# A change to a kernel

A Trainium2 kernel in raw Bass. Each change is traced through the code before it is run; then its result is given, and at the end why.

## The inputs

From the reference program:

~~~python
kernel_name = 'mk_audio_tower_d1_tok_audfeat1024_r4_a0508b'
~~~

The reference program's inputs, by name, type and shape:

~~~text
x: float32 [64, 125, 256]
L0_tok_Wd: float32 [512, 512]
L0_tok_bd: float32 [512]
L0_tok_Wp: float32 [256, 512]
L0_tok_bp: float32 [256]
L0_tok_gamma: float32 [256]
L0_tok_beta: float32 [256]
L0_attn_Wq: float32 [256, 256]
L0_attn_Wk: float32 [256, 256]
L0_attn_Wv: float32 [256, 256]
L0_attn_Wo: float32 [256, 256]
L0_attn_W_down_kv: float32 [256, 64]
L0_attn_W_up_k: float32 [64, 256]
L0_attn_W_up_v: float32 [64, 256]
L0_ffn_W1: float32 [4, 256, 1024]
L0_ffn_b1: float32 [4, 1024]
L0_ffn_W2: float32 [4, 1024, 256]
L0_ffn_b2: float32 [4, 256]
L0_ffn_Wu: float32 [256, 1]
L0_ffn_bu: float32 [1]
~~~

## The kernel

This version passes the check below. Parts that the changes do not touch are left out, as marked.

~~~python
from contextlib import ExitStack
import concourse.bass as bass
from concourse import mybir
F32 = mybir.dt.float32
F32R = mybir.dt.float32r
ALU = mybir.AluOpType
ACT = mybir.ActivationFunctionType
AX = mybir.AxisListType
P = 128
CLIPS, FRAMES, D = 64, 125, 256
S = FRAMES // 2
HALF = 64
TILES = CLIPS // 2
ROWS = 2 * S
F2D = 2 * D
HEADS, DH, LAT = 16, 16, 64
QUADS, HPQ = 4, 4
FF, EXPERTS = 1024, 4
KD, KF, KT = D // P, F2D // P, FF // P
CHUNKS, TPC = 8, TILES // 8
CW = TPC * ROWS
# ... lines 22 to 26 left out
WCOLS = KD * FF
PREP = 2 * WCOLS // CHUNKS
def build(nc, x, Wd, bd, Wp, bp, gamma, beta, Wq, Wk, Wv, Wo, Wdown, Wupk, Wupv,
          W1, b1, W2, b2, Wu, bu, c_ident, c_decay, c_headmask, c_gate, out):
    ctx = ExitStack()
    with ctx:
        def sem(name):
            return ctx.enter_context(nc.semaphore(name))
        def sb(name, shape, dt=F32, stack=None):
            return (stack or ctx).enter_context(nc.sbuf_tensor(name, shape, dt))
        x2_hi = sb("x2_hi", [P, KD, TILES * ROWS], F32R)
        x2_lo = sb("x2_lo", [P, KD, TILES * ROWS], F32R)
        resid = sb("resid", [P, TILES, D])
# ... lines 40 to 46 stand in the diff
        u_den = sb("u_den", [P, TPC])
# ... lines 48 to 54 stand in the diff
        psum = ctx.enter_context(nc.psum_tensor("psum", [P, 8, 512], F32))
        scratch = resid[:, :, :].rearrange("p t d -> p (t d)")
        used = [0]
        def stage(cols):
            used[0] += cols
            return scratch[:, used[0] - cols:used[0]]
        wd_raw = stage(KF * F2D).rearrange("p (a b) -> p a b", a=KF)
        wp_raw = stage(KD * F2D).rearrange("p (a b) -> p a b", a=KD)
        wk_raw = stage(KD * D)
        wv_raw = stage(KD * D)
# ... lines 65 to 71 stand in the diff
        pa = ExitStack()
        wdT_hi = sb("wdT_hi", [P, KF, F2D], F32R, pa)
        wdT_lo = sb("wdT_lo", [P, KF, F2D], F32R, pa)
        wpT_hi = sb("wpT_hi", [P, KF, D], F32R, pa)
# ... lines 76 to 78 left out
        wkvd = sb("wkvd", [P, KD, LAT], stack=pa)
# ... lines 80 to 84 left out
        wu_b = sb("wu_b", [P, D], stack=pa)
        decay = sb("decay", [P, S], stack=pa)
        headmask = sb("headmask", [P, HPQ], stack=pa)
        neg_half = sb("neg_half", [P, 1], stack=pa)
# ... lines 89 to 96 stand in the diff
        y_ve = sb("y_ve", [P, 1], stack=pa)
        y_rstd = sb("y_rstd", [P, 1], stack=pa)
# ... lines 99 to 107 left out
        xnT = sb("xnT", [P, KD, P], stack=pa)
# ... lines 109 to 112 left out
        v_bd = sb("v_bd", [P, HEADS // 2, 2, 2, DH], stack=pa)
# ... lines 114 to 116 left out
        probs = sb("probs", [P, HEADS, HALF], stack=pa)
        pT = sb("pT", [P, HEADS // 2, P], stack=pa)
        o_sb = sb("o_sb", [P, HEADS, DH], stack=pa)
        oT = sb("oT", [P, KD, P], stack=pa)
        xn2 = sb("xn2", [P, D], stack=pa)
        logit_terms = sb("logit_terms", [P, D], stack=pa)
        pa.close()
        pb = ExitStack()
# ... lines 125 to 153 stand in the diff
        x_loaded = sem("x_loaded")
        x_turned, xT_hi_ok, xT_lo_ok, hid_sum = sem("x_turned"), sem("xT_hi_ok"), sem("xT_lo_ok"), sem("hid_sum")
        hid_ok, hid_turned, hidT_hi_ok, hidT_lo_ok = sem("hid_ok"), sem("hid_turned"), sem("hidT_hi_ok"), sem("hidT_lo_ok")
        y_sum, y_st_ok, y_mv_ok, y_ve_ok, y_rstd_ok = (sem(s) for s in ("y_sum", "y_st_ok", "y_mv_ok", "y_ve_ok", "y_rstd_ok"))
        y_normed, y_scaled, h0_ok = sem("y_normed"), sem("y_scaled"), sem("h0_ok")
        h0_st_ok, h0_mv_ok, h0_ve_ok, h0_rstd_ok = sem("h0_st_ok"), sem("h0_mv_ok"), sem("h0_ve_ok"), sem("h0_rstd_ok")
        xn_ok, xn_turned, xnT_ok, q_sum = sem("xn_ok"), sem("xn_turned"), sem("xnT_ok"), sem("q_sum")
        lat_ok, q_ok, k_sum, k_cp_ok, k_exp_ok = (sem(s) for s in ("lat_ok", "q_ok", "k_sum", "k_cp_ok", "k_exp_ok"))
        v_sum, v_ok, lat_sum = sem("v_sum"), sem("v_ok"), sem("lat_sum")
        sc_sum, sc_clipped, sc_decayed, max_ok, sc_shifted = (sem(s) for s in ("sc_sum", "sc_clipped", "sc_decayed", "max_ok", "sc_shifted"))
        probs_ok, sum_ok, inv_ok, p_turned, pT_ok = (sem(s) for s in ("probs_ok", "sum_ok", "inv_ok", "p_turned", "pT_ok"))
        pv_sum, o_ok, o_turned, oT_ok, at_sum = (sem(s) for s in ("pv_sum", "o_ok", "o_turned", "oT_ok", "at_sum"))
        h1_ok, h1_st_ok, h1_mv_ok, h1_ve_ok, h1_rstd_ok = (sem(s) for s in ("h1_ok", "h1_st_ok", "h1_mv_ok", "h1_ve_ok", "h1_rstd_ok"))
# ... lines 167 to 175 stand in the diff
            if isinstance(n, int):
                count = min(n + more, TILES) * each
                if count > 0:
                    eng.wait_ge(s, count)
            else:
# ... lines 181 to 186 stand in the diff
                    step(m, j, TPC * m + j)
            with eng.Fori(PEELED, CHUNKS) as m:
                for j in range(TPC):
                    step(m, j, m * TPC + j)
            for j in range(LAST_LAG):
                step(CHUNKS, j, TILES + j)
        def ffn_in_window(m):
            return not isinstance(m, int) or m >= 2
        def older(m, age):
            return not isinstance(m, int) or m >= age
# ... lines 197 to 203 stand in the diff
        def _(sp):
            for t in range(2):
                sp.dma_start(wd_raw[:, 2 * t:2 * t + 2, :], Wd.rearrange("(a p) f -> p a f", p=P)[:, 2 * t:2 * t + 2, :]).then_inc(ld_tok, 16)
            sp.dma_start(ident[:, :], c_ident).then_inc(ld_small, 16)
            sp.dma_start(wp_raw, Wp.rearrange("(a p) f -> p a f", p=P)).then_inc(ld_tok, 16)
            sp.wait_ge(zeroed, 1)
            def load_x(n):
                if not runs(n, 0):
                    return
                wait(sp, x_turned, n)
                for half in range(2):
                    rows = x[bass.ds(2 * n + half, 1), 0:2 * S, :].rearrange("a (t j) d -> (a t) (j d)", j=2)
                    for a, b in ((0, 48), (48, S)):
                        sp.dma_start(x_sb[HALF * half + a:HALF * half + b, :], rows[a:b, :]).then_inc(x_loaded, 16)
            load_x(0)
            for row in (0, 32):
                sp.dma_start(bias_raw[row:row + 1, 0:F2D], bd.rearrange("(a d) -> a d", a=1)).then_inc(ld_bias, 16)
                sp.dma_start(bias_raw[row:row + 1, F2D:], bp.rearrange("(a d) -> a d", a=1)).then_inc(ld_bias, 16)
            for src, dst in ((Wk, wk_raw), (Wv, wv_raw), (Wdown, wdown), (Wq, wq), (Wo, wo)):
                d = dst if len(dst.shape) == 3 else dst.rearrange("p (a b) -> p a b", a=KD)
# ... lines 224 to 231 stand in the diff
            sp.dma_start(neg_bu[:, :], bu.partition_broadcast(P)).then_inc(ld_small, 16)
# ... lines 233 to 238 stand in the diff
                    return
                load_x(n)
                if isinstance(n, int) and n == 1:
                    sp.wait_ge(we0_lo, 1)
                    sp.dma_start(we_raw0.rearrange("p (k f) -> p k f", k=KT), W2[0].rearrange("(k p) f -> p k f", p=P)).then_inc(ld_we0, 16)
            steps(sp, step)
            sp.wait_ge(y_sum, TILES)
            for e in range(1, EXPERTS):
                if e > 1:
                    sp.wait_ge(we_lo_ok, CHUNKS * (e - 1))
# ... lines 249 to 255 stand in the diff
                        r = resid[:, bass.ds(TPC * c + j, 1), :].rearrange("p t d -> p (t d)")
                        for a, b in ((0, 48), (48, S)):
                            sp.dma_start(o[a:b, :], r[HALF * half + a:HALF * half + b, :]).then_inc(stored, 16)
            sp.wait_ge(stored, 16 * 4 * TILES)
        @block.gpsimd
        def _(pool):
# ... lines 262 to 264 left out
            nc.gpsimd.memset(neg_half[:, :], -0.5).then_inc(zeroed, 1)
            nc.gpsimd.memset(eps[:, :], LN_EPS).then_inc(zeroed, 1)
# ... lines 267 to 274 stand in the diff
                wait(pool, ve_ok, n, 1)
                nc.gpsimd.tensor_tensor(r[:, :], ve[:, :], neg_half[:, :], ALU.pow).then_inc(r_ok, 1)
            def pause():
                nc.gpsimd.tensor_tensor(tick[:, :], eps[:, :], eps[:, :], ALU.add)
            def step(m, j, n):
                if runs(n, 1):
# ... lines 281 to 283 left out
                    nc.gpsimd.tensor_tensor(h, h, gamma_b[:, :], ALU.mult).then_inc(y_scaled, 1)
# ... lines 285 to 293 left out
                if runs(n, 1):
                    wait(pool, k_cp_ok, n - 1, 1)
                    wait(pool, sc_sum, n - 1)
                    nc.gpsimd.tensor_tensor(
# ... lines 298 to 300 left out
                        ALU.mult).then_inc(k_exp_ok, 1)
                if isinstance(n, int) and n < 2:
                    part = slice(n * WCOLS, (n + 1) * WCOLS)
                    pool.wait_ge(we0_hi, n + 1)
# ... lines 305 to 310 stand in the diff
                    pool.wait_ge(we_hi_ok, c + (CHUNKS * (e - 1) + 1))
                    nc.gpsimd.tensor_tensor(we_lo[e % 2][:, part], we_raw[:, part],
                                            we_hi[e % 2][:, part].bitcast(F32), ALU.subtract).then_inc(we_lo_ok, 1)
        @block.scalar
        def _(act):
            for k in range(N_SPLIT):
                act.wait_ge(setup_pe, k + 1)
                if k < KF:
                    dst = wdT_hi[:, k, :]
                else:
                    dst = wpT_hi[:, 2 * (k - KF):2 * (k - KF) + 2, :].rearrange("p a d -> p (a d)")
                nc.scalar.activation(dst, psum[:, k, :], ACT.Copy).then_inc(setup_hi, 1)
            act.wait_ge(zeroed, 8)
            act.wait_ge(ld_bias, 64)
# ... lines 325 to 350 stand in the diff
            def step(m, j, n):
                if runs(n, 3):
                    wait(act, p_turned, n - 3, 1)
                    wait(act, pv_sum, n - 3)
# ... lines 355 to 357 left out
                    last.then_inc(pT_ok, 1)
                if runs(n, 0):
                    wait(act, x_turned, n, 1)
                    wait(act, y_sum, n)
                    nc.scalar.activation(xT_hi[:, :, :], ps_xT, ACT.Copy).then_inc(xT_hi_ok, 1)
# ... lines 363 to 380 stand in the diff
                if runs(n, 2):
                    wait(act, v_sum, n - 2, 1)
                    wait(act, pv_sum, n - 2)
                    pv = ps_v.rearrange("p (h e d) -> p h e d", h=HEADS // 2, e=2)
                    for clip in range(2):
                        for par in range(2):
                            last = nc.scalar.activation(
# ... lines 388 to 395 stand in the diff
                    nc.scalar.activation(xnT[:, :, :].rearrange("p k c -> p (k c)"), ps_xnT, ACT.Copy).then_inc(xnT_ok, 1)
                if runs(n, 3):
# ... lines 398 to 405 stand in the diff
                    wait(act, k_sum, n - 1)
                    nc.scalar.activation(latT[:, :], ps_lat, ACT.Copy).then_inc(lat_ok, 1)
# ... lines 408 to 428 left out
            act.wait_ge(at_sum, TILES)
            act.wait_ge(xn2_turned, TILES)
            act.wait_ge(g_exp, CHUNKS)
            act.wait_ge(w_ok, CHUNKS)
            def split_next(e, c):
                part = bass.ds(PREP * c, PREP)
                act.wait_ge(ld_we, 32 * (e + 1))
                if e:
                    act.wait_ge(f2_sum, KT * CHUNKS * e)
                nc.scalar.activation(we_hi[(e + 1) % 2][:, part], we_raw[:, part], ACT.Copy).then_inc(we_hi_ok, 1)
# ... lines 439 to 450 stand in the diff
            for k in range(N_SPLIT):
                dve.wait_ge(setup_hi, k + 1)
                if k < KF:
                    dst, hi = wdT_lo[:, k, :], wdT_hi[:, k, :]
                else:
                    two = slice(2 * (k - KF), 2 * (k - KF) + 2)
                    dst = wpT_lo[:, two, :].rearrange("p a d -> p (a d)")
                    hi = wpT_hi[:, two, :].rearrange("p a d -> p (a d)")
                nc.vector.tensor_tensor(dst, psum[:, k, :], hi.bitcast(F32), ALU.subtract).then_inc(setup_lo, 1)
            dve.wait_ge(ld_att, 5 * 16)
            nc.vector.tensor_tensor(wkv[:, :, :].rearrange("p a b -> p (a b)"), wk_raw, wv_raw, ALU.add).then_inc(wkv_sum, 1)
# ... lines 462 to 464 left out
            bias_lo = k_exp[:, :, :, :].rearrange("p c h k -> p (c h k)")[32:33, 0:F2D + D]
            nc.vector.tensor_copy(hi32, bias_raw[32:33, :]).then_inc(bias_done, 1)
            dve.wait_ge(bias_done, 1)
# ... lines 468 to 483 stand in the diff
                dve.wait_ge(g_step, c * 3 + 2)
                nc.vector.reciprocal(u[:, :], u_den[:, :]).then_inc(g_step, 1)
                dve.wait_ge(g_step, c * 3 + 3)
                for e in range(EXPERTS):
# ... lines 488 to 491 left out
                nc.vector.tensor_tensor(w_gate[:, :, bass.ds(c * TPC, TPC)], w_step[:, :, :],
                                        u[:, :].unsqueeze(1).broadcast_to([P, EXPERTS, TPC]), ALU.mult).then_inc(w_ok, 1)
            def step(m, j, n):
                if runs(n, 1):
                    wait(dve, y_rstd_ok, n - 1, 1)
                    if isinstance(n, int) and n == 1:
                        dve.wait_ge(setup_hi, N_SPLIT + 3)
# ... lines 499 to 504 stand in the diff
                    wait(dve, xT_hi_ok, n, 1)
                    nc.vector.tensor_tensor(xT_lo[:, :, :], ps_xT, xT_hi[:, :, :].bitcast(F32), ALU.subtract).then_inc(xT_lo_ok, 1)
                if runs(n, 4):
# ... lines 508 to 519 stand in the diff
                                            ALU.max, ALU.min).then_inc(sc_clipped, 1)
                if runs(n, 1):
                    wait(dve, h0_ok, n - 1, 1)
                if runs(n, 2):
                    wait(dve, sc_clipped, n - 2, 1)
                    nc.vector.tensor_tensor(ps_sc_h, ps_sc_h,
                                            decay[:, :].unsqueeze(1).unsqueeze(1).broadcast_to([P, 2, 2 * HPQ, S]),
                                            ALU.mult).then_inc(sc_decayed, 1)
                if runs(n, 1):
                    nc.vector.bn_stats(h0_stats[:, :], tile_rows(n - 1)).then_inc(h0_st_ok, 1)
# ... lines 530 to 537 left out
                if runs(n, 2):
# ... lines 539 to 542 left out
                    nc.vector.tensor_tensor(
                        probs[:, :, 0:S].rearrange("p (b h) k -> p b h k", b=2), ps_sc_h,
# ... lines 545 to 551 stand in the diff
                    nc.vector.tensor_tensor(
                        x2_lo[:, :, cols].rearrange("p k (b t) -> p k b t", b=2),
                        ps_x2T.rearrange("p (k b t) -> p k b t", k=KD, b=2)[:, :, :, 0:S],
                        x2_hi[:, :, cols].rearrange("p k (b t) -> p k b t", b=2).bitcast(F32),
                        ALU.subtract).then_inc(x2_lo_ok, 1)
                if runs(n, 3):
                    wait(dve, pv_sum, n - 3, 1)
                    wait(dve, inv_ok, n - 3, 1)
                    wait(dve, o_turned, n - 3)
                    for clip in range(2):
                        rows = slice(HALF * clip, HALF * (clip + 1))
                        last = nc.vector.tensor_tensor(
# ... lines 564 to 566 left out
                    last.then_inc(o_ok, 1)
                if runs(n, 1):
                    wait(dve, h0_rstd_ok, n - 1, 1)
# ... lines 570 to 586 stand in the diff
                if runs(n, 0):
# ... lines 588 to 595 left out
                if runs(n, 3):
                    wait(dve, at_sum, n - 3, 1)
                    nc.vector.tensor_tensor(tile_rows(n - 3), ps_at, tile_rows(n - 3), ALU.add).then_inc(h1_ok, 1)
            steps(dve, step)
# ... lines 600 to 620 stand in the diff
                last.then_inc(setup_pe, 1)
            for k2 in range(KF // 2):
                for i in range(2):
                    for d in range(KD):
                        k = 2 * k2 + i
                        last = nc.tensor.transpose(psum[:, KF + k2, (KD * i + d) * P:(KD * i + d + 1) * P],
# ... lines 627 to 638 stand in the diff
                    last = nc.tensor.matmul(psum[:, 7, 128 + i * LAT:128 + (i + 1) * LAT], wkvT[:, j, i * P:(i + 1) * P],
                                            wdown[:, j, :], start=(j == 0), stop=(j == KD - 1))
            last.then_inc(setup_pe, 1)
            pe.wait_ge(setup_lo, N_SPLIT)
            pe.wait_ge(setup_hi, N_SPLIT + 3)
            pe.wait_ge(bias_h, 1)
            pe.wait_ge(bias_done, 3)
            pe.wait_ge(ld_up, 32)
            def split_product(dst, lhs_hi, lhs_lo, rhs_hi, rhs_lo, first, last):
                nc.tensor.matmul(dst, lhs_hi, rhs_hi, start=first, stop=False)
                nc.tensor.matmul(dst, lhs_hi, rhs_lo, start=False, stop=False)
                return nc.tensor.matmul(dst, lhs_lo, rhs_hi, start=False, stop=last)
            def first_layer(e, g, c, f, bank, free):
                if not isinstance(free, int) or free > 0:
                    pe.wait_ge(h_lo_ok, free)
                w_hi = we_hi[e % 2][:, 0:WCOLS].rearrange("p (k f) -> p k f", k=KD)
                w_lo = we_lo[e % 2][:, 0:WCOLS].rearrange("p (k f) -> p k f", k=KD)
                cols, feats = bass.ds(c * CW, CW), slice(f * P, (f + 1) * P)
                for k in range(KD):
# ... lines 658 to 682 stand in the diff
                    last.then_inc(p_turned, 1)
                if runs(n, 0):
                    wait(pe, x_loaded, n, 1, 64)
                    wait(pe, q_ok, n - 1)
                    for k in range(KF):
                        last = nc.tensor.transpose(ps_xT[:, k, :], x_sb[:, k * P:(k + 1) * P], ident[:, :])
# ... lines 689 to 700 stand in the diff
                    if runs(n, 3):
                        wait(pe, pT_ok, n - 3, 1)
# ... lines 703 to 706 left out
                if runs(n, 0):
# ... lines 708 to 710 left out
                    for k in range(KF):
                        last = split_product(ps_h, xT_hi[:, k, :], xT_lo[:, k, :], wdT_hi[:, k, :], wdT_lo[:, k, :],
                                             False, k == KF - 1)
# ... lines 714 to 730 stand in the diff
                        wait(pe, xT_lo_ok, n, 1)
# ... lines 732 to 750 stand in the diff
                        wait(pe, x2_lo_ok, n - 4, 1)
                    elif runs(n, 0):
                        wait(pe, xT_lo_ok, n, 1)
                    for k in range(KD):
                        last = nc.tensor.transpose(ps_xnT[:, k * P:(k + 1) * P], xn[:, k * P:(k + 1) * P], ident[:, :])
# ... lines 756 to 763 stand in the diff
                    last.then_inc(o_turned, 1)
                if runs(n, 0):
                    wait(pe, hidT_lo_ok, n, 1)
                    nc.tensor.matmul(ps_y, ones[:, :], bias2[:, F2D:], start=True, stop=False)
                    for k in range(KF):
# ... lines 769 to 822 stand in the diff
_OUT = (CLIPS, S, D)
# ... lines 824 to 848 left out
~~~

## The check

Each version is built for the chip and then run in the instruction-level simulator with its race detector on. The run must end, and the outputs must be finite and agree with the reference within bounds. A version can fail by a data race, a semaphore race, a deadlock, NaN or inf, wrong values, a read of memory that it has not written, or a refusal by the build. The simulator fills memory that was never written with NaN and refuses most reads of bytes that still belong to an earlier tile.

## Change 1, to the kernel above

~~~diff
--- before.py
+++ after.py
@@ -40,7 +40,8 @@
         we_hi = [sb("we_hi0", [P, 2 * WCOLS], F32R)]
         we_lo = [sb("we_lo0", [P, 2 * WCOLS], F32R)]
         ident = sb("ident_sb", [P, P])
-        b12T = sb("b12T", [P, EXPERTS * KT + EXPERTS * KD])
+        b1T = sb("b1T", [P, EXPERTS * KT])
+        b2_b = sb("b2_b", [P, EXPERTS, D])
         gate = sb("gate", [P, 2 * EXPERTS])
         logit = sb("logit", [P, TPC])
         u_exp = sb("u_exp", [P, TPC])
@@ -48,7 +49,6 @@
         u = sb("u", [P, TPC])
         w_step = sb("w_step", [P, EXPERTS, TPC])
         neg_bu = sb("neg_bu", [P, 1])
-        y_sb = sb("y_sb", [P, KD, 2 * TPC, HALF])
         eps = sb("eps", [P, 1])
         tick = sb("tick", [P, 1])
         w_gate = sb("w_gate", [P, EXPERTS, TILES])
@@ -65,7 +65,7 @@
         wkv = stage(KD * D).rearrange("p (a b) -> p a b", a=KD)
         wkvT = stage(KD * D).rearrange("p (a b) -> p a b", a=KD)
         wdown = stage(KD * LAT).rearrange("p (a b) -> p a b", a=KD)
-        b12_raw = stage(P)
+        b1_raw = stage(P)
         we_raw0 = stage(WCOLS)
         bias_raw = stage(F2D + D)
         assert used[0] <= TILES * D
@@ -89,8 +89,8 @@
         x_sb = sb("x_sb", [P, F2D], stack=pa)
         xT_hi = sb("xT_hi", [P, KF, P], F32R, pa)
         xT_lo = sb("xT_lo", [P, KF, P], F32R, pa)
-        ha_hi = sb("ha_hi", [P, CW], F32R, pa)
-        ha_lo = sb("ha_lo", [P, CW], F32R, pa)
+        ha_hi = sb("ha_hi", [P, 2 * TPC, HALF], F32R, pa)
+        ha_lo = sb("ha_lo", [P, 2 * TPC, HALF], F32R, pa)
         hid = sb("hid", [P, F2D], stack=pa)
         y_stats = sb("y_stats", [P, 6], stack=pa)
         y_mv = sb("y_mv", [P, 2], stack=pa)
@@ -125,29 +125,28 @@
         we_raw = sb("we_raw", [P, 2 * WCOLS], stack=pb)
         we_hi.append(sb("we_hi1", [P, 2 * WCOLS], F32R, pb))
         we_lo.append(sb("we_lo1", [P, 2 * WCOLS], F32R, pb))
-        h_hi = sb("h_hi", [P, 4, CW], F32R, pb)
-        h_lo = sb("h_lo", [P, 4, CW], F32R, pb)
+        h_hi = sb("h_hi", [P, 4, 2 * TPC, HALF], F32R, pb)
+        h_lo = sb("h_lo", [P, 4, 2 * TPC, HALF], F32R, pb)
         pb.close()
         bk_f, bk_y, bk_s, bk_h, bk_x, bk_o = (0, 5, 6), 1, 3, 5, 6, 7
         ps_xT = psum[:, bk_x, :].rearrange("p (k c) -> p k c", k=KF)
         ps_x2T = psum[:, bk_x, 0:KD * P]
         ps_xnT = psum[:, bk_x, 0:KD * P]
         ps_q = psum[:, bk_x, 0:KD * P].rearrange("p (m c) -> p m c", m=KD)
-        ps_lat = psum[0:LAT, bk_o, 0:P]
+        ps_lat = psum[0:LAT, bk_s, 0:P]
         ps_sc = psum[:, bk_s:bk_s + 2, 0:2 * HPQ * S]
         ps_sc_h = ps_sc.rearrange("p b (h k) -> p b h k", k=S)
         ps_pT = psum[:, bk_s:bk_s + 2, :]
         ps_h = psum[:, bk_h, :]
         ps_hT = psum[:, bk_h, :].rearrange("p (k c) -> p k c", k=KF)
         ps_y = psum[:, bk_h, 0:D]
-        ps_v = psum[:, bk_o, 0:D]
+        ps_v = psum[:, bk_s + 1, 0:D]
         ps_at = psum[:, bk_o, 0:D]
         ps_oT = psum[:, bk_o, 0:KD * P]
-        ps_ye = psum[:, bk_o, 0:D]
         ps_k = psum[:, bk_o, 0:KD * P].rearrange("p (m c) -> p m c", m=KD)
         ps_pv = psum[:, bk_o, :].rearrange("p (h b e d) -> p h b e d", h=HEADS // 2, b=2, e=2)
-        ps_yeT = psum[:, bk_s:bk_s + 2, :].rearrange("p b (j d) -> p (b j) d", j=2)
-        ld_tok, ld_att, ld_small, ld_b12, ld_up = (sem(s) for s in ("ld_tok", "ld_att", "ld_small", "ld_b12", "ld_up"))
+        ps_e = psum[:, bk_y:bk_y + 2, :].rearrange("p b (j d) -> p (b j) d", j=2)
+        ld_tok, ld_att, ld_small, ld_b1, ld_up = (sem(s) for s in ("ld_tok", "ld_att", "ld_small", "ld_b1", "ld_up"))
         ld_bias, ld_we0, ld_we = sem("ld_bias"), sem("ld_we0"), sem("ld_we")
         zeroed, wkv_sum, setup_pe, setup_hi, setup_lo = (sem(s) for s in ("zeroed", "wkv_sum", "setup_pe", "setup_hi", "setup_lo"))
         bias_h, bias_done, we0_hi, we0_lo = sem("bias_h"), sem("bias_done"), sem("we0_hi"), sem("we0_lo")
@@ -167,9 +166,10 @@
         xn2_ok, xn2_turned, x2_hi_ok, x2_lo_ok, logit_ok = (sem(s) for s in ("xn2_ok", "xn2_turned", "x2_hi_ok", "x2_lo_ok", "logit_ok"))
         g_exp, g_step, w_ok = sem("g_exp"), sem("g_step"), sem("w_ok")
         f1_sum, h_ok, h_hi_ok, h_lo_ok, f2_sum = (sem(s) for s in ("f1_sum", "h_ok", "h_hi_ok", "h_lo_ok", "f2_sum"))
-        y_pad, ye_ok, ye_turned, acc_ok = sem("y_pad"), sem("ye_ok"), sem("ye_turned"), sem("acc_ok")
+        h_pad, y_added, b2_added = sem("h_pad"), sem("y_added"), sem("b2_added")
         we_hi_ok, we_lo_ok, stored = sem("we_hi_ok"), sem("we_lo_ok"), sem("stored")
         N_SPLIT = KF + KF // 2
+        N_SMALL = 9
         def runs(n, lag):
             return not isinstance(n, int) or 0 <= n - lag < TILES
         def wait(eng, s, n, more=0, each=1):
@@ -181,6 +181,8 @@
                 eng.wait_ge(s, (n + more) * each)
         def tile_rows(t):
             return resid[:, bass.ds(t, 1), :].rearrange("p t d -> p (t d)")
+        def clips_of(bank):
+            return psum[:, bank, 0:CW].rearrange("p (b t) -> p b t", t=S)
         def steps(eng, step):
             for m in range(PEELED):
                 for j in range(TPC):
@@ -197,7 +199,8 @@
         def chunks(eng, chunk):
             chunk(0, CHUNKS - 1)
             for e in range(1, EXPERTS):
-                with eng.Fori(0, CHUNKS) as c:
+                chunk(e, 0)
+                with eng.Fori(1, CHUNKS) as c:
                     chunk(e, c)
         block = ctx.enter_context(nc.Block())
         @block.sync
@@ -224,8 +227,7 @@
                 sp.dma_start(d[:, :, :], src.rearrange("(a p) f -> p a f", p=P)).then_inc(ld_att, 16)
             sp.dma_start(wup[:, 0:D], Wupk).then_inc(ld_up, 16)
             sp.dma_start(wup[:, D:], Wupv).then_inc(ld_up, 16)
-            sp.dma_start(b12_raw[0:EXPERTS * KT, :], b1.rearrange("e (f p) -> (e f) p", p=P)).then_inc(ld_b12, 16)
-            sp.dma_start(b12_raw[EXPERTS * KT:EXPERTS * (KT + KD), :], b2.rearrange("e (f p) -> (e f) p", p=P)).then_inc(ld_b12, 16)
+            sp.dma_start(b1_raw[0:EXPERTS * KT, :], b1.rearrange("e (f p) -> (e f) p", p=P)).then_inc(ld_b1, 16)
             sp.dma_start(gamma_b[:, :], gamma.partition_broadcast(P)).then_inc(ld_small, 16)
             sp.dma_start(beta_b[:, :], beta.partition_broadcast(P)).then_inc(ld_small, 16)
             sp.dma_start(wu_b[:, :], Wu.rearrange("d o -> (d o)").partition_broadcast(P)).then_inc(ld_small, 16)
@@ -233,6 +235,7 @@
             sp.dma_start(decay[:, :], c_decay).then_inc(ld_small, 16)
             sp.dma_start(headmask[:, :], c_headmask).then_inc(ld_small, 16)
             sp.dma_start(gate[:, :], c_gate).then_inc(ld_small, 16)
+            sp.dma_start(b2_b[:, :, :].rearrange("p e d -> p (e d)"), b2.rearrange("e d -> (e d)").partition_broadcast(P)).then_inc(ld_small, 16)
             sp.dma_start(we_raw0.rearrange("p (k f) -> p k f", k=KD), W1[0].rearrange("(k p) f -> p k f", p=P)).then_inc(ld_we0, 16)
             def step(m, j, n):
                 if isinstance(n, int) and n == 0:
@@ -249,7 +252,8 @@
                 sp.dma_start(we_raw[:, 0:WCOLS].rearrange("p (k f) -> p k f", k=KD), W1[e].rearrange("(k p) f -> p k f", p=P)).then_inc(ld_we, 16)
                 sp.dma_start(we_raw[:, WCOLS:].rearrange("p (k f) -> p k f", k=KT), W2[e].rearrange("(k p) f -> p k f", p=P)).then_inc(ld_we, 16)
             with sp.Fori(0, CHUNKS) as c:
-                sp.wait_ge(acc_ok, c * TPC + TPC * ((EXPERTS - 1) * CHUNKS + 1))
+                sp.wait_ge(y_added, c * TPC + TPC * ((EXPERTS - 1) * CHUNKS + 1))
+                sp.wait_ge(b2_added, c * TPC + TPC * ((EXPERTS - 1) * CHUNKS + 1))
                 for half in range(2):
                     for j in range(TPC):
                         o = out[bass.ds(2 * TPC * c + (2 * j + half), 1), :, :].rearrange("a t d -> (a t) d")
@@ -267,8 +271,9 @@
             nc.gpsimd.memset(probs[:, :, :], 0.0).then_inc(zeroed, 1)
             nc.gpsimd.memset(q_bd[:, :, :], 0.0).then_inc(zeroed, 1)
             nc.gpsimd.memset(v_bd[:, :, :, :, :], 0.0).then_inc(zeroed, 1)
-            nc.gpsimd.memset(y_sb[:, :, :, :], 0.0).then_inc(y_pad, 1)
-            pool.wait_ge(ld_small, 8 * 16)
+            for ha in (ha_hi, ha_lo):
+                nc.gpsimd.memset(ha[:, :, S:].bitcast(F32), 0.0).then_inc(h_pad, 1)
+            pool.wait_ge(ld_small, N_SMALL * 16)
             def rstd(n, mv, mv_ok, ve, ve_ok, r, r_ok):
                 wait(pool, mv_ok, n, 1)
                 nc.gpsimd.tensor_tensor(ve[:, :], mv[:, 1:2], eps[:, :], ALU.add).then_inc(ve_ok, 1)
@@ -305,6 +310,9 @@
                     nc.gpsimd.tensor_tensor(we_lo[0][:, part], we_raw0, we_hi[0][:, part].bitcast(F32),
                                             ALU.subtract).then_inc(we0_lo, 1)
             steps(pool, step)
+            pool.wait_ge(at_sum, TILES)
+            for h in (h_hi, h_lo):
+                nc.gpsimd.memset(h[:, :, :, S:].bitcast(F32), 0.0).then_inc(h_pad, 1)
             for e in range(1, EXPERTS):
                 with pool.Fori(0, CHUNKS) as c:
                     part = bass.ds(PREP * c, PREP)
@@ -325,26 +333,18 @@
             nc.scalar.activation(bias2[0:1, :], bias_raw[0:1, :], ACT.Copy).then_inc(bias_h, 1)
             act.wait_ge(setup_pe, N_SPLIT + 1)
             nc.scalar.activation(wkvT[:, :, :].rearrange("p a b -> p (a b)"), psum[:, 6, :], ACT.Copy).then_inc(setup_hi, 1)
-            nc.scalar.activation(b12T[:, :], psum[:, 7, 0:EXPERTS * (KT + KD)], ACT.Copy).then_inc(setup_hi, 1)
+            nc.scalar.activation(b1T[:, :], psum[:, 7, 0:EXPERTS * KT], ACT.Copy).then_inc(setup_hi, 1)
             act.wait_ge(setup_pe, N_SPLIT + 2)
             nc.scalar.activation(wkvd[:, :, :].rearrange("p a b -> p (a b)"), psum[:, 7, 128:128 + KD * LAT], ACT.Copy).then_inc(setup_hi, 1)
-            def hidden(e, g, f, bank, hi, used):
+            def hidden_relu(e, g, f, bank):
                 act.wait_ge(f1_sum, g * KT + (f + 1))
                 nc.scalar.activation(psum[:, bank, 0:CW], psum[:, bank, 0:CW], ACT.Relu,
-                                     bias=b12T[:, e * KT + f:e * KT + f + 1]).then_inc(h_ok, 1)
+                                     bias=b1T[:, e * KT + f:e * KT + f + 1]).then_inc(h_ok, 1)
+            def hidden_hi(g, f, bank, hi, used):
                 act.wait_ge(h_ok, g * KT + (f + 1))
                 if not isinstance(used, int) or used > 0:
                     act.wait_ge(f2_sum, used)
-                nc.scalar.activation(hi, psum[:, bank, 0:CW], ACT.Copy).then_inc(h_hi_ok, 1)
-            def expert_out(e, g):
-                act.wait_ge(f2_sum, g * KT + KT)
-                if not isinstance(g, int) or g > 0:
-                    act.wait_ge(ye_turned, g * TPC)
-                for d in range(KD):
-                    col = EXPERTS * KT + e * KD + d
-                    nc.scalar.activation(y_sb[:, d, :, 0:S],
-                                         psum[:, bk_y + d, 0:CW].rearrange("p (b t) -> p b t", t=S), ACT.Identity,
-                                         bias=b12T[:, col:col + 1]).then_inc(ye_ok, 1)
+                nc.scalar.activation(hi[:, :, 0:S], clips_of(bank), ACT.Copy).then_inc(h_hi_ok, 1)
             def gate_exp(c):
                 act.wait_ge(logit_ok, c * TPC + TPC)
                 nc.scalar.activation(u_exp[:, :], logit[:, :], ACT.Exp, bias=neg_bu[:, 0:1], scale=-1.0).then_inc(g_exp, 1)
@@ -363,18 +363,24 @@
                 if j == 0 and older(m, 2):
                     gate_exp(m - 2)
                 if ffn_in_window(m):
-                    hidden(0, m - 2, 2 * j, bk_f[0], ha_hi[:, :], (m - 2) * KT + 2 * j)
+                    hidden_relu(0, m - 2, 2 * j, bk_f[0])
+                    hidden_hi(m - 2, 2 * j, bk_f[0], ha_hi, (m - 2) * KT + 2 * j)
                 if runs(n, 0):
                     wait(act, hid_sum, n, 1)
                     wait(act, hid_turned, n)
                     nc.scalar.activation(hid[:, :], ps_h, ACT.Tanh).then_inc(hid_ok, 1)
                 if ffn_in_window(m):
-                    hidden(0, m - 2, 2 * j + 1, bk_f[0], ha_hi[:, :], (m - 2) * KT + (2 * j + 1))
+                    hidden_relu(0, m - 2, 2 * j + 1, bk_f[0])
                 if runs(n, 4):
                     wait(act, xn2_turned, n - 4, 1)
                     nc.scalar.activation(
                         x2_hi[:, :, bass.ds(ROWS * (n - 4), ROWS)].rearrange("p k (b t) -> p k b t", b=2),
                         ps_x2T.rearrange("p (k b t) -> p k b t", k=KD, b=2)[:, :, :, 0:S], ACT.Copy).then_inc(x2_hi_ok, 1)
+                if ffn_in_window(m):
+                    hidden_hi(m - 2, 2 * j + 1, bk_f[0], ha_hi, (m - 2) * KT + (2 * j + 1))
+                if runs(n, 2):
+                    wait(act, sc_shifted, n - 2, 1)
+                    nc.scalar.activation(probs[:, :, 0:S], probs[:, :, 0:S], ACT.Exp).then_inc(probs_ok, 1)
                 if runs(n, 0):
                     wait(act, hid_turned, n, 1)
                     nc.scalar.activation(xT_hi[:, :, :], ps_hT, ACT.Copy).then_inc(hidT_hi_ok, 1)
@@ -388,8 +394,6 @@
                                 v_bd[HALF * par:HALF * (par + 1), :, clip, par, :],
                                 pv[HALF * clip:HALF * (clip + 1), :, par, :], ACT.Copy)
                     last.then_inc(v_ok, 1)
-                    wait(act, sc_shifted, n - 2, 1)
-                    nc.scalar.activation(probs[:, :, 0:S], probs[:, :, 0:S], ACT.Exp).then_inc(probs_ok, 1)
                 if runs(n, 1):
                     wait(act, xn_turned, n - 1, 1)
                     wait(act, q_sum, n - 1)
@@ -398,8 +402,6 @@
                     wait(act, o_turned, n - 3, 1)
                     wait(act, at_sum, n - 3)
                     nc.scalar.activation(oT[:, :, :].rearrange("p k c -> p (k c)"), ps_oT, ACT.Copy).then_inc(oT_ok, 1)
-                if j == TPC - 1 and ffn_in_window(m):
-                    expert_out(0, m - 2)
                 if runs(n, 1):
                     wait(act, lat_sum, n - 1, 1)
                     wait(act, v_sum, n - 1)
@@ -439,12 +441,13 @@
             def chunk(e, c):
                 g = c + CHUNKS * e
                 for f in range(KT):
-                    hidden(e, g, f, bk_f[f % 3], h_hi[:, f % 4, :], g * KT + (f - 3) if f >= 4 or e else 0)
+                    bank = bk_f[f % 3]
+                    hidden_relu(e, g, f, bank)
+                    hidden_hi(g, f, bank, h_hi[:, f % 4, :, :], g * KT + (f - 3) if f >= 4 or e else 0)
                     if e == 0:
                         split_next(0, f)
                     if f == KT - 3 and 0 < e < EXPERTS - 1:
                         split_next(e, c)
-                expert_out(e, g)
             chunks(act, chunk)
         @block.vector
         def _(dve):
@@ -468,16 +471,25 @@
             nc.vector.tensor_tensor(bias_lo, bias_raw[32:33, :], hi32.bitcast(F32), ALU.subtract).then_inc(bias_done, 1)
             dve.wait_ge(bias_done, 2)
             nc.vector.tensor_copy(hi32, bias_lo).then_inc(bias_done, 1)
-            dve.wait_ge(ld_small, 8 * 16)
+            dve.wait_ge(ld_small, N_SMALL * 16)
             nc.vector.tensor_scalar(neg_bu[:, :], neg_bu[:, :], -1.0, None, ALU.mult).then_inc(g_step, 1)
             def hidden_lo(g, f, bank, hi, lo):
                 dve.wait_ge(h_hi_ok, g * KT + (f + 1))
-                nc.vector.tensor_tensor(lo, psum[:, bank, 0:CW], hi.bitcast(F32), ALU.subtract).then_inc(h_lo_ok, 1)
-            def add_tile(src, t, col, count):
-                dve.wait_ge(ye_turned, count)
-                flat = w_gate[:, :, :].rearrange("p e t -> p (e t)")
-                nc.vector.scalar_tensor_tensor(out=tile_rows(t), in0=src, scalar=flat[:, bass.ds(col, 1)], in1=tile_rows(t),
-                                               op0=ALU.mult, op1=ALU.add).then_inc(acc_ok, 1)
+                nc.vector.tensor_tensor(lo[:, :, 0:S], clips_of(bank), hi[:, :, 0:S].bitcast(F32), ALU.subtract).then_inc(h_lo_ok, 1)
+            def weight(e, t):
+                return w_gate[:, e, :][:, bass.ds(t, 1)]
+            def add_output(e, c, g):
+                dve.wait_ge(b2_added, g * TPC + TPC)
+                dve.wait_ge(f2_sum, g * KT + KT)
+                for j in range(TPC):
+                    t = tile_rows(c * TPC + j)
+                    nc.vector.scalar_tensor_tensor(out=t, in0=ps_e[:, j, :], scalar=weight(e, c * TPC + j), in1=t,
+                                                   op0=ALU.mult, op1=ALU.add).then_inc(y_added, 1)
+            def add_bias(e, t, g):
+                if not isinstance(g, int) or g > 0:
+                    dve.wait_ge(y_added, g * TPC)
+                nc.vector.scalar_tensor_tensor(out=tile_rows(t), in0=b2_b[:, e, :], scalar=weight(e, t), in1=tile_rows(t),
+                                               op0=ALU.mult, op1=ALU.add).then_inc(b2_added, 1)
             def gate_weights(c):
                 dve.wait_ge(g_exp, c + 1)
                 nc.vector.tensor_scalar(u_den[:, :], u_exp[:, :], 1.0, None, ALU.add).then_inc(g_step, 1)
@@ -499,6 +511,8 @@
                         dve.wait_ge(setup_pe, N_SPLIT + 2)
                     nc.vector.tensor_scalar(tile_rows(n - 1), ps_y, y_mv[:, 0:1], y_rstd[:, 0:1],
                                             ALU.subtract, ALU.mult).then_inc(y_normed, 1)
+                if j == 0 and older(m, 3):
+                    add_output(0, m - 3, m - 3)
                 if runs(n, 4):
                     wait(dve, h1_ok, n - 4, 1)
                 if runs(n, 0):
@@ -508,12 +522,9 @@
                     nc.vector.bn_stats(h1_stats[:, :], tile_rows(n - 4)).then_inc(h1_st_ok, 1)
                     wait(dve, h1_st_ok, n - 4, 1)
                 if ffn_in_window(m):
-                    hidden_lo(m - 2, 2 * j, bk_f[0], ha_hi[:, :], ha_lo[:, :])
+                    hidden_lo(m - 2, 2 * j, bk_f[0], ha_hi, ha_lo)
                 if runs(n, 4):
                     nc.vector.bn_aggr(h1_mv[:, :], h1_stats[:, :]).then_inc(h1_mv_ok, 1)
-                if older(m, 3):
-                    t = (m - 3) * TPC + j
-                    add_tile(ps_ye, t, t, t + 1)
                 if runs(n, 2):
                     wait(dve, sc_sum, n - 2, 1)
                     nc.vector.tensor_scalar(ps_sc, ps_sc, -CLAMP * SCALE_INV, CLAMP * SCALE_INV,
@@ -545,7 +556,7 @@
                         row_max[:, :].rearrange("p (b h) -> p b h", b=2).unsqueeze(3).broadcast_to([P, 2, 2 * HPQ, S]),
                         ALU.subtract).then_inc(sc_shifted, 1)
                 if ffn_in_window(m):
-                    hidden_lo(m - 2, 2 * j + 1, bk_f[0], ha_hi[:, :], ha_lo[:, :])
+                    hidden_lo(m - 2, 2 * j + 1, bk_f[0], ha_hi, ha_lo)
                 if runs(n, 4):
                     wait(dve, x2_hi_ok, n - 4, 1)
                     cols = bass.ds(ROWS * (n - 4), ROWS)
@@ -570,17 +581,21 @@
                     wait(dve, xn_turned, n - 1)
                     nc.vector.tensor_scalar(xn[:, :], tile_rows(n - 1), h0_mv[:, 0:1], h0_rstd[:, 0:1],
                                             ALU.subtract, ALU.mult).then_inc(xn_ok, 1)
+                if runs(n, 0):
+                    wait(dve, hidT_hi_ok, n, 1)
+                    nc.vector.tensor_tensor(xT_lo[:, :, :], ps_hT, xT_hi[:, :, :].bitcast(F32), ALU.subtract).then_inc(hidT_lo_ok, 1)
                 if runs(n, 4):
                     wait(dve, xn2_ok, n - 4, 1)
                     if j == 0 and older(m, 2):
                         dve.wait_ge(g_exp, m - 1)
                     nc.vector.tensor_tensor_reduce(logit_terms[:, :], xn2[:, :], wu_b[:, :], 1.0, 0.0, ALU.mult, ALU.add,
                                                    logit[:, j:j + 1]).then_inc(logit_ok, 1)
-                if runs(n, 0):
-                    wait(dve, hidT_hi_ok, n, 1)
-                    nc.vector.tensor_tensor(xT_lo[:, :, :], ps_hT, xT_hi[:, :, :].bitcast(F32), ALU.subtract).then_inc(hidT_lo_ok, 1)
-                if j == 1 and older(m, 2):
+                if j == 0 and older(m, 2):
                     gate_weights(m - 2)
+                if ffn_in_window(m):
+                    if j == 0:
+                        dve.wait_ge(w_ok, m - 1)
+                    add_bias(0, (m - 2) * TPC + j, m - 2)
                 if runs(n, 2):
                     wait(dve, probs_ok, n - 2, 1)
                     nc.vector.tensor_reduce(row_sum[:, :], probs[:, :, 0:S], AX.X, ALU.add).then_inc(sum_ok, 1)
@@ -600,21 +615,23 @@
             gate_weights(CHUNKS - 1)
             dve.wait_ge(at_sum, TILES)
             dve.wait_ge(xn2_turned, TILES)
-            def add_chunk(e, before, g):
-                for j in range(TPC):
-                    add_tile(ps_yeT[:, j, :], before * TPC + j, g * TPC + (j - TPC), g * TPC)
             def chunk(e, c):
                 g = c + CHUNKS * e
                 for f in range(KT):
-                    hidden_lo(g, f, bk_f[f % 3], h_hi[:, f % 4, :], h_lo[:, f % 4, :])
-                    if f == 2:
-                        add_chunk(e, (c + (CHUNKS - 1)) % CHUNKS, g)
+                    hidden_lo(g, f, bk_f[f % 3], h_hi[:, f % 4, :, :], h_lo[:, f % 4, :, :])
+                    if f == 0:
+                        if e and isinstance(c, int):
+                            add_output(e - 1, CHUNKS - 1, g - 1)
+                        else:
+                            add_output(e, c - 1, g - 1)
+                    if f >= TPC:
+                        add_bias(e, c * TPC + (f - TPC), g)
             chunks(dve, chunk)
-            add_chunk(EXPERTS - 1, CHUNKS - 1, CHUNKS * EXPERTS)
+            add_output(EXPERTS - 1, CHUNKS - 1, CHUNKS * EXPERTS - 1)
         @block.tensor
         def _(pe):
             pe.wait_ge(ld_tok, 3 * 16)
-            pe.wait_ge(ld_small, 8 * 16)
+            pe.wait_ge(ld_small, N_SMALL * 16)
             for k in range(KF):
                 for g in range(KF):
                     last = nc.tensor.transpose(psum[:, k, g * P:(g + 1) * P], wd_raw[:, g, k * P:(k + 1) * P], ident[:, :])
@@ -627,12 +644,12 @@
                                                    wp_raw[:, d, k * P:(k + 1) * P], ident[:, :])
                 last.then_inc(setup_pe, 1)
             pe.wait_ge(wkv_sum, 1)
-            pe.wait_ge(ld_b12, 32)
+            pe.wait_ge(ld_b1, 16)
             for j in range(KD):
                 for i in range(KD):
                     nc.tensor.transpose(psum[:, 6, (KD * j + i) * P:(KD * j + i + 1) * P], wkv[:, i, j * P:(j + 1) * P], ident[:, :])
-            nb = EXPERTS * (KT + KD)
-            nc.tensor.transpose(psum[:, 7, 0:nb], b12_raw[0:nb, :], ident[0:nb, 0:nb]).then_inc(setup_pe, 1)
+            nb = EXPERTS * KT
+            nc.tensor.transpose(psum[:, 7, 0:nb], b1_raw[0:nb, :], ident[0:nb, 0:nb]).then_inc(setup_pe, 1)
             pe.wait_ge(setup_hi, N_SPLIT + 2)
             for i in range(KD):
                 for j in range(KD):
@@ -658,25 +675,24 @@
                     last = split_product(psum[:, bank, 0:CW], w_hi[:, k, feats], w_lo[:, k, feats],
                                          x2_hi[:, k, cols], x2_lo[:, k, cols], k == 0, k == KD - 1)
                 last.then_inc(f1_sum, 1)
+            def rows_of(h, j):
+                return h[:, 2 * j:2 * j + 2, :].rearrange("p b t -> p (b t)")
             def second_layer(e, g, f, hi, lo):
                 pe.wait_ge(h_lo_ok, g * KT + (f + 1))
                 if f == 0 and (not isinstance(g, int) or g > 0):
-                    pe.wait_ge(ye_ok, g * KD)
+                    pe.wait_ge(y_added, g * TPC)
                 w_hi = we_hi[e % 2][:, WCOLS:].rearrange("p (k d) -> p k d", k=KT)
                 w_lo = we_lo[e % 2][:, WCOLS:].rearrange("p (k d) -> p k d", k=KT)
-                for d in range(KD):
-                    last = split_product(psum[:, bk_y + d, 0:CW], w_hi[:, f, d * P:(d + 1) * P], w_lo[:, f, d * P:(d + 1) * P],
-                                         hi, lo, f == 0, f == KT - 1)
+                for j in range(TPC):
+                    last = split_product(ps_e[:, j, :], rows_of(hi, j), rows_of(lo, j), w_hi[:, f, :], w_lo[:, f, :],
+                                         f == 0 and j % 2 == 0, f == KT - 1 and j % 2 == 1)
                 last.then_inc(f2_sum, 1)
-            def turn_tile(j, dst):
-                for d in range(KD):
-                    last = nc.tensor.transpose(dst[:, d * P:(d + 1) * P],
-                                               y_sb[:, d, 2 * j:2 * j + 2, :].rearrange("p b t -> p (b t)"), ident[:, :])
-                last.then_inc(ye_turned, 1)
             def step(m, j, n):
                 ffn, g = ffn_in_window(m), m - 2
                 if runs(n, 3):
                     wait(pe, probs_ok, n - 3, 1)
+                    wait(pe, v_ok, n - 3, 1)
+                    wait(pe, lat_ok, n - 2, 1)
                     for h in range(HEADS // 2):
                         last = nc.tensor.transpose(ps_pT[:, h // 4, (h % 4) * P:(h % 4 + 1) * P],
                                                    probs[:, 2 * h:2 * h + 2, :].rearrange("p e k -> p (e k)"), ident[:, :])
@@ -689,12 +705,6 @@
                     last.then_inc(x_turned, 1)
                 if ffn:
                     first_layer(0, g, g, 2 * j, bk_f[0], g * KT + 2 * j)
-                if older(m, 3):
-                    pe.wait_ge(ye_ok, g * KD)
-                    wait(pe, k_cp_ok, n - 2, 1)
-                    if isinstance(n, int) and n > TILES + 1:
-                        pe.wait_ge(h1_ok, n - 3)
-                    turn_tile(j, ps_ye)
                 if runs(n, 2):
                     wait(pe, q_ok, n - 2, 1)
                     wait(pe, k_exp_ok, n - 2, 1)
@@ -714,17 +724,6 @@
                     last.then_inc(hid_sum, 1)
                 if ffn:
                     first_layer(0, g, g, 2 * j + 1, bk_f[0], g * KT + (2 * j + 1))
-                    second_layer(0, g, 2 * j, ha_hi[:, :], ha_lo[:, :])
-                if runs(n, 3):
-                    wait(pe, pT_ok, n - 3, 1)
-                    wait(pe, v_ok, n - 3, 1)
-                    wait(pe, k_cp_ok, n - 2, 1)
-                    if older(m, 3):
-                        pe.wait_ge(acc_ok, (m - 3) * TPC + (j + 1))
-                    for h in range(HEADS // 2):
-                        last = nc.tensor.matmul(ps_pv[:, h, :, :, :].rearrange("p b e d -> p (b e d)"), pT[:, h, :],
-                                                v_bd[:, h, :, :, :].rearrange("p b e d -> p (b e d)"), start=True, stop=True)
-                    last.then_inc(pv_sum, 1)
                 if runs(n, 4):
                     wait(pe, xn2_ok, n - 4, 1)
                     if runs(n, 0):
@@ -732,19 +731,27 @@
                     for k in range(KD):
                         last = nc.tensor.transpose(ps_x2T[:, k * P:(k + 1) * P], xn2[:, k * P:(k + 1) * P], ident[:, :])
                     last.then_inc(xn2_turned, 1)
+                if ffn:
+                    second_layer(0, g, 2 * j, ha_hi, ha_lo)
+                if runs(n, 3):
+                    wait(pe, pT_ok, n - 3, 1)
+                    wait(pe, v_ok, n - 3, 1)
+                    wait(pe, k_cp_ok, n - 2, 1)
+                    for h in range(HEADS // 2):
+                        last = nc.tensor.matmul(ps_pv[:, h, :, :, :].rearrange("p b e d -> p (b e d)"), pT[:, h, :],
+                                                v_bd[:, h, :, :, :].rearrange("p b e d -> p (b e d)"), start=True, stop=True)
+                    last.then_inc(pv_sum, 1)
                 if runs(n, 0):
                     wait(pe, hid_ok, n, 1)
                     for k in range(KF):
                         last = nc.tensor.transpose(ps_hT[:, k, :], hid[:, k * P:(k + 1) * P], ident[:, :])
                     last.then_inc(hid_turned, 1)
+                if ffn:
+                    second_layer(0, g, 2 * j + 1, ha_hi, ha_lo)
                 if runs(n, 2):
                     wait(pe, lat_ok, n - 2, 1)
-                    wait(pe, k_cp_ok, n - 2, 1)
-                    if runs(n, 3):
-                        wait(pe, o_ok, n - 3, 1)
+                    wait(pe, sc_shifted, n - 2, 1)
                     nc.tensor.matmul(ps_v, latT[:, :], wup[:, D:], start=True, stop=True).then_inc(v_sum, 1)
-                if ffn:
-                    second_layer(0, g, 2 * j + 1, ha_hi[:, :], ha_lo[:, :])
                 if runs(n, 1):
                     wait(pe, xn_ok, n - 1, 1)
                     if runs(n, 4):
@@ -756,8 +763,6 @@
                     last.then_inc(xn_turned, 1)
                 if runs(n, 3):
                     wait(pe, o_ok, n - 3, 1)
-                    if runs(n, 2):
-                        wait(pe, v_ok, n - 2, 1)
                     for k in range(KD):
                         last = nc.tensor.transpose(ps_oT[:, k * P:(k + 1) * P],
                                                    o_sb[:, k * P // DH:(k + 1) * P // DH, :].rearrange("p h d -> p (h d)"), ident[:, :])
@@ -769,54 +774,47 @@
                         last = split_product(ps_y, xT_hi[:, k, :], xT_lo[:, k, :], wpT_hi[:, k, :], wpT_lo[:, k, :],
                                              False, k == KF - 1)
                     last.then_inc(y_sum, 1)
+                if runs(n, 1):
+                    wait(pe, xnT_ok, n - 1, 1)
+                    for k in range(KD):
+                        last = nc.tensor.matmul(ps_lat, wkvd[:, k, :], xnT[:, k, :], start=(k == 0), stop=(k == KD - 1))
+                    last.then_inc(lat_sum, 1)
                 if runs(n, 3):
                     wait(pe, oT_ok, n - 3, 1)
                     for k in range(KD):
                         last = nc.tensor.matmul(ps_at, oT[:, k, :], wo[:, k, :], start=(k == 0), stop=(k == KD - 1))
                     last.then_inc(at_sum, 1)
                 if runs(n, 1):
-                    wait(pe, xnT_ok, n - 1, 1)
                     for q in range(KD):
                         for k in range(KD):
                             last = nc.tensor.matmul(ps_q[:, q, :], wq[:, k, q * P:(q + 1) * P], xnT[:, k, :],
                                                     start=(k == 0), stop=(k == KD - 1))
-                        if q == 0:
-                            if runs(n, 3):
-                                wait(pe, h1_ok, n - 3, 1)
-                            elif runs(n, 2):
-                                wait(pe, v_ok, n - 2, 1)
-                            for k in range(KD):
-                                lat = nc.tensor.matmul(ps_lat, wkvd[:, k, :], xnT[:, k, :], start=(k == 0), stop=(k == KD - 1))
-                            lat.then_inc(lat_sum, 1)
                     last.then_inc(q_sum, 1)
                     wait(pe, lat_ok, n - 1, 1)
+                    if runs(n, 3):
+                        wait(pe, h1_ok, n - 3, 1)
                     for q in range(KD):
                         last = nc.tensor.matmul(ps_k[:, q, :], wup[:, q * P:(q + 1) * P], latT[:, :], start=True, stop=True)
                     last.then_inc(k_sum, 1)
                 if isinstance(m, int) and m == 1 and j == TPC - 1:
                     pe.wait_ge(we0_lo, 2)
+                    pe.wait_ge(h_pad, 2)
             steps(pe, step)
             pe.wait_ge(h1_ok, TILES)
             pe.wait_ge(x2_lo_ok, TILES)
             pe.wait_ge(y_normed, TILES)
+            pe.wait_ge(h_pad, 4)
             def chunk(e, c):
                 g = c + CHUNKS * e
                 if e:
                     pe.wait_ge(we_lo_ok, CHUNKS * e)
                 for f in range(3):
                     first_layer(e, g, c, f, bk_f[f], g * KT)
-                turn_chunk(g)
                 for f in range(KT):
-                    second_layer(e, g, f, h_hi[:, f % 4, :], h_lo[:, f % 4, :])
+                    second_layer(e, g, f, h_hi[:, f % 4, :, :], h_lo[:, f % 4, :, :])
                     if f + 3 < KT:
                         first_layer(e, g, c, f + 3, bk_f[f % 3], g * KT + (f + 1))
-            def turn_chunk(g):
-                pe.wait_ge(ye_ok, g * KD)
-                pe.wait_ge(acc_ok, g * TPC - TPC)
-                for j in range(TPC):
-                    turn_tile(j, ps_yeT[:, j, :])
             chunks(pe, chunk)
-            turn_chunk(CHUNKS * EXPERTS)
 _INS = ['x', 'L0_tok_Wd', 'L0_tok_bd', 'L0_tok_Wp', 'L0_tok_bp', 'L0_tok_gamma', 'L0_tok_beta', 'L0_attn_Wq',
         'L0_attn_Wk', 'L0_attn_Wv', 'L0_attn_Wo', 'L0_attn_W_down_kv', 'L0_attn_W_up_k', 'L0_attn_W_up_v',
         'L0_ffn_W1', 'L0_ffn_b1', 'L0_ffn_W2', 'L0_ffn_b2', 'L0_ffn_Wu', 'L0_ffn_bu']
~~~

### Trace

1. The hunks, in order.
   - Buffers: `b12T` becomes `b1T` plus `b2_b`; `y_sb` goes; `b1_raw` replaces `b12_raw`; `ha_*` and `h_*` gain 64-wide clip rows.
   - PSUM: `ps_lat` moves to bank 3, `ps_v` to bank 4; `ps_e` covers banks 1 and 2; `ps_ye` and `ps_yeT` go.
   - Semaphores: `h_pad`, `y_added`, `b2_added` arrive; `y_pad`, `ye_ok`, `ye_turned`, `acc_ok` go; `N_SMALL = 9`.
   - `chunks` peels c = 0.
   - SP: loads `b1` and `b2_b`; the store waits on the new counts.
   - Pool: zeroes pads of `ha`, then of `h` after `at_sum`.
   - ACT: `hidden` is split; `expert_out` goes; the probs Exp moves up.
   - DVE: `add_output`, `add_bias`; hidT and gate work reordered.
   - PE: second layer emits rows directly; the transposes of expert output go; xn2, v, lat, q, k are reordered.

2. Setup. The small loads number ident, gamma, beta, Wu, bu, decay, headmask, gate = 8, plus `b2_b` = 9 = `N_SMALL`. All waits ask for the full 144. `b1` gives 16 on `ld_b1`, and PE waits 16. Its transpose fills bank 7 columns 0:32, which is what `b1T` copies. Space: `b2_b` adds 4096 B, `y_sb` gave back 4096, `b12T` saves 32, `ha` adds 128: about 96 B net. The larger `h_*` sit in `pb`, 64 KiB in all, over `pa`.

3. Second-layer shapes. `rows_of(hi, j)` takes clips 2j and 2j+1, 2 × 64 = 128 stationary columns, contiguous. The moving operand is `w_hi[:, f, :]`, 256 wide. Output `ps_e[:, j, :]` is [128, 256]; j = 0, 1 in bank 1, j = 2, 3 in bank 2. Rows land at 64·clip + t, the layout of `tile_rows` and of the store's `HALF * half + a`.

4. Do two groups in a bank clear each other? Start is `f == 0 and j % 2 == 0`. For j = 0 the first product clears bank 1's bits and writes columns 0:256. For j = 1 start is False and columns 256:512 have clear bits, so they are overwritten; later products add. The Trainium skill's PSUM page allows exactly this: first flag only on the first matmul of the bank, disjoint columns. At f = 1 to 7 no start occurs, so all add.

5. Are rows 62 and 63 of each clip defined? ACT and DVE write only `0:S`. Pool memsets `ha[:, :, S:]` twice; PE waits `h_pad` 2 at m = 1, j = 3, before the first window FFN at m = 2. For `h` PE waits `h_pad` 4 before chunk(0, 7). The last two increments wait for `at_sum` 32, which PE reaches first, so no cycle. Each wait asks for every increment possible so far.

6. Does the `h` memset, gated only by `at_sum` 32, hit live `pa` data? `ha` is still used in step n = 35, and `xn2` too. `h_hi` begins 49152 B into the region. Adding `pa`: wdT 16384, wpT_hi 4096, three unseen lines (wpT_lo, wq, wo would give 8192), `wkvd` 512, five unseen lines (about 7.7 KB for wup, bias2, ones, gamma, beta), wu_b 1024, small ones, `x_sb` 2048, xT 4096, `ha` 4096: `ha_lo` ends near 48.4 KB, below 49152; the first pad is at 49400. `hid` onward overlaps, but hid, xn, q/k, v_bd and probs are finished once tile 31's `at_sum` is reached. With probs and pT (8192 B) and o, oT after them, `xn2` and `logit_terms` lie past 65536. The h1 statistics are near 50.7 KB, and pads are 8 B in each 256. The exact offsets depend on lines left out; nothing printed shows an overlap.

7. Banks 3 and 4, step n. pT(n-3) waits `probs_ok`, `v_ok` to n-2, `lat_ok` to n-1: v(n-3) and lat(n-2) have been read. Scores(n-2) wait `pT_ok`. v(n-2) goes to bank 4 after `sc_shifted` n-1, so DVE has left both banks. lat(n-1) goes to bank 3 later on PE; ACT may then read v in bank 4, a different bank. First trip n = 1: lat(0) with banks 3 and 4 used only by setup, whose readers PE waited for with `setup_lo` and `setup_hi`; n = 2: scores(0) follow step 1's `lat_ok` wait. Tail n = 33: the `lat_ok` count clamps at 32. `latT` is rewritten only after `v_sum` and `k_sum` n-1. No unordered pair appears.

8. Bank 7. pv(n-3) waits `k_cp_ok` n-1; oT waits `o_ok`; at waits `oT_ok`; k(n-1) now waits `h1_ok` n-2. At n = 2, k(1) follows the `k_exp_ok` wait, whose producer waited `k_cp_ok`. The dropped waits on ye and v concerned users that have left this bank.

9. Counts in the window, m = 3, j = 0. DVE `add_output(0, 0, 0)` wants `b2_added` 4 (made in m = 2) and `f2_sum` 8 (PE's end of m = 2). It makes `y_added` 4. PE's second layer, g = 1, f = 0 waits 4. `add_bias(0, 4, 1)` waits 4 too. Weights: `gate_weights(1)` just before raises `w_ok` to 2 = m-1; its logits for tiles 4 to 7 ended at n = 11, before n = 12. Tail m = 8: `add_output(0, 5, 5)`, biases of chunk 6.

10. Counts in chunks. chunk(0, 7), g = 7: `add_output(0, 6, 6)` wants 28 and 56. Biases of tiles 28 to 31 need `w_ok` 8 ordered: `hidden_lo` waits `h_hi_ok`, made after ACT's wait for `w_ok` CHUNKS. chunk(1, 0), g = 8: `add_output(0, 7, 7)`, giving 32; biases wait 32. Middle (2, 3), g = 19: `add_output(2, 2, 18)`. Final `add_output(3, 7, 31)` gives 128. Store c = 0 wants 100 = 4·25; c = 7 wants 128.

11. Could the reorder deadlock? PE: first(2j+1), xn2 turn, second(2j), pv, hid turn, second(2j+1), v. ACT: relu(2j+1), x2_hi, hi(2j+1) waiting `f2_sum` of 2j, Exp, hidT, v. x2_hi needs only the xn2 turn, which PE issues before second(2j). DVE's `sc_shifted` precedes its `hidden_lo(2j+1)`, so Exp's wait is met. Second(2j+1) needs that `hidden_lo`, which needs hi(2j+1), earlier on ACT than Exp. Later, lat needs `xnT_ok`, at needs `oT_ok`, k needs `lat_ok` then `h1_ok`; ACT and DVE issue them in that order. No cycle.

12. Remaining operands. `clips_of` is [128, 8, 62] in PSUM, with one PSUM input per DVE operation; Pool touches SBUF only. `add_bias` on tile n-8 follows that tile's `xn2_ok` by four steps. Buffer `h` slot f%4 is reused after `f2_sum` g·8 + f-3, which covers f-4.

13. Forecast: a pass. The riskiest new access is Pool's memset of the `h` pads over old `pa` bytes; `pool.wait_ge(at_sum, TILES)` closes it for attention buffers and the offsets keep `ha` and `xn2` out, with some doubt from unseen declarations. A race there would be the first alternative.

Verdict before the run: it passes the check (chance of passing: 77 in 100).

### Result

The version passed the check.

## Why change 1 passed

A near version failed with a data race:

~~~text
RaceCondition: Single-core race (core 0)
READ(resid) without proper synchronization with prior op WRITE(resid) which is DVE instruction #927, but this READ is only synchronized with DVE instructions through #926.
[cut]
~~~

From that version to this one:

~~~diff
--- before.py
+++ after.py
@@ -480,4 +480,5 @@
                 return w_gate[:, e, :][:, bass.ds(t, 1)]
             def add_output(e, c, g):
+                dve.wait_ge(b2_added, g * TPC + TPC)
                 dve.wait_ge(f2_sum, g * KT + KT)
                 for j in range(TPC):
~~~

The easiest place to break is `resid`. On one engine, `add_bias` writes `tile_rows(t)` and `add_output` later reads and rewrites the same tile as `in1=t`. The Trainium skill's VectorE page says the DRAIN does not make a same-engine read-after-write safe. Issue order is therefore not enough: a semaphore must order the pair.

`dve.wait_ge(b2_added, g * TPC + TPC)` does that, since it asks for all four bias additions of chunk g. In the other direction `add_bias` waits `y_added`.

The near version lacked only this wait and kept `dve.wait_ge(f2_sum, g * KT + KT)`. That wait reaches back to Vector work through `second_layer`, which waits `h_lo_ok`, so it covers `hidden_lo` up to f = 7. In `chunk`, `add_bias` for f = 7 is issued after that `hidden_lo`. The next trip calls `add_output` after its f = 0 `hidden_lo`.

The message fits: synchronized through #926, the write is #927. Likely #926 is the f = 7 `hidden_lo`, #927 the last bias addition, and the reader `add_output` at j = 3; the message does not name the reader. The rule comes from the skill page and the message agrees. The pass in the simulator does not settle the chip; no chip run is shown.

The trace in hindsight. Steps 9 and 10 decided it: they count `b2_added` 4, 28 and 128 correctly. They did not say that the wait guards a same-engine write and read of `resid`, and step 13 named the `h` pad memset as the riskiest access instead.

One slip, in step 7: "Tail n = 33: the `lat_ok` count clamps at 32". At n = 33 the count is n - 2 + 1 = 32 without clamping; clamping first acts at n = 34, where 33 becomes 32.

Step 6 rested on left-out declarations for its offsets. The pass shows that the checker found no overlap fault there; it does not confirm the offsets.

To carry over. When a change splits one accumulation into two Vector instructions that update the same tile, check that a wait that covers the first, or an explicit drain, stands before the second. A wait on another engine covers only the Vector work that engine's own waits reach back to, which here ended one instruction short.
